# A change to a kernel

A Trainium2 kernel in raw Bass. Each change is traced through the code before it is run; then its result is given, and at the end why.

## The inputs

From the reference program:

~~~python
kernel_name = 'mk_seq_preln_d1_jaxref_r4_9157f5'
~~~

The reference program's inputs, by name, type and shape:

~~~text
L0_attn_hidden_states: float32 [2, 1024, 512]
L0_attn_residual: float32 [2, 512, 512]
L0_attn_W_in: float32 [512, 2368]
L0_attn_conv_w: float32 [1280, 4]
L0_attn_conv_b: float32 [1280]
L0_attn_A_log: float32 [64]
L0_attn_D: float32 [64]
L0_attn_dt_bias: float32 [64]
L0_attn_norm_w: float32 [1024]
L0_attn_W_out: float32 [1024, 512]
L0_attn_mup_vector: float32 [2368]
L0_ffn_gate_w: float32 [1408, 512]
L0_ffn_up_w: float32 [1408, 512]
L0_ffn_down_w: float32 [512, 1408]
L0_ffn_gate_s: float32 [1408]
L0_ffn_up_s: float32 [1408]
L0_ffn_down_s: float32 [512]
~~~

## The kernel

This version passes the check below. Parts that the changes do not touch are left out, as marked.

~~~python
import concourse.bass as bass
from concourse import mybir
from contextlib import ExitStack
import numpy as np
F32 = mybir.dt.float32
F32R = mybir.dt.float32r
ACT = mybir.ActivationFunctionType
ALU = mybir.AluOpType
P = 128
BATCH, LEN, HID = 2, 1024, 512
D_SSM, STATE, HEADS, TAPS = 1024, 128, 64, 4
HEAD = D_SSM // HEADS
INTER = 1408
EPS = 1e-5
BLOCKS = LEN // P
TOK = BATCH * P
KT = HID // P
ZT = D_SSM // P
CT = ZT + 2
PT = ZT + CT + 1
COLS = PT * P
GROUPS = 8
GH = HEADS // GROUPS
RING = 4
EVENTS = 10
PIECES = EVENTS + ZT // 2
DT_AT = 2 * D_SSM + 2 * STATE
AHEAD = 1
LOGN = 12
C_MUP, C_CW, C_CB, C_D, C_NW, C_DTB, C_ALOG = 0, PT, PT + 4 * CT, PT + 5 * CT, PT + 5 * CT + ZT, PT + 5 * CT + 2 * ZT, PT + 5 * CT + 2 * ZT + 1
C_N = C_ALOG + 1
MT = INTER // P
BT = 512
NB = BATCH * LEN // BT
TT = BT // P
def log1p_coefficients():
    k = np.arange(LOGN)
    nodes = 0.5 + 0.5 * np.cos(np.pi * (2 * k + 1) / (2 * LOGN))
    cheb = np.polynomial.chebyshev.Chebyshev.fit(nodes, np.log1p(nodes) / nodes, LOGN - 1, domain=[0, 1])
    return [float(c) for c in cheb.convert(kind=np.polynomial.Polynomial, domain=[-1, 1], window=[-1, 1]).coef]
def mixer_phase(nc, x, w_in, w_out, packed, decay_dram, x1_dram):
    with ExitStack() as ctx:
        def sb(name, shape, dt=F32):
            return ctx.enter_context(nc.sbuf_tensor(name, shape, dt))
        def sem(name):
            return ctx.enter_context(nc.semaphore(name))
        win_hi, win_lo = sb("win_hi", [P, KT, COLS], F32R), sb("win_lo", [P, KT, COLS], F32R)
        wout_hi, wout_lo = sb("wout_hi", [P, ZT, HID], F32R), sb("wout_lo", [P, ZT, HID], F32R)
        ring = sb("ring", [P, RING, GH, P])
        eye = sb("eye", [P, GH, P])
        cin = sb("cin", [P, CT, BATCH, P + TAPS - 1])
# ... lines 52 to 77 left out
        def pb(name, banks=1):
            return ctx.enter_context(nc.psum_tensor(name, [P, 512 * banks], F32))
# ... lines 80 to 83 left out
        consts_in = sem("consts_in")
        raw_in = [sem(f"raw_in{n}") for n in range(PIECES)]
        hi_made, lo_made = sem("hi_made"), sem("lo_made")
        zeroed, filled = sem("zeroed"), sem("filled")
        a_made, a_negated = sem("a_made"), sem("a_negated")
# ... lines 89 to 122 left out
        def by_k(t, k):
            return t.rearrange("p (k n) -> p k n", k=k)
# ... lines 125 to 128 left out
        LANDED_X = 6
        def piece(n):
            if n < EVENTS:
                tiles = event_tiles(n)
                cols = slice(tiles[0] * P, (tiles[-1] + 1) * P)
                return win_hi[:, :, cols], win_lo[:, :, cols], by_k(landing[n], KT)
            k = slice(2 * (n - EVENTS), 2 * (n - EVENTS) + 2)
            return wout_hi[:, k, :], wout_lo[:, k, :], by_k(landing[n], 2)
        CONV_ORDER = [ZT, ZT + 1] + list(range(ZT))
        CONV_RUNS = [CONV_ORDER[0:2], CONV_ORDER[2:6], CONV_ORDER[6:10]]
        TAP_AT = {mk: n for n, mk in enumerate((m, k) for run in CONV_RUNS for k in range(1, TAPS) for m in run)}
        N_TAPS = len(TAP_AT)
        eye1 = eye[:, 0, :]
        flat = "p g t -> p (g t)"
        SLOT_USES = GROUPS // RING
        POOL_MIXES = GROUPS - 1
        def col(at):
            return consts[:, at:at + 1]
        block = ctx.enter_context(nc.Block())
        @block.sync
        def _(sp):
            sp.dma_start(xin[:], x_by_block[0]).then_inc(x_in, 16)
            sp.dma_start(consts[:], packed).then_inc(consts_in, 16)
            for n in range(PIECES):
                raw = piece(n)[2]
                if n == 0:
                    for half in range(2):
                        sp.dma_start(raw[:, :, half * HEADS:(half + 1) * HEADS],
                                     w_in_t[:, :, DT_AT:DT_AT + HEADS]).then_inc(raw_in[n], 16)
                elif n < EVENTS:
                    at = event_tiles(n)[0] * P
                    sp.dma_start(raw, w_in_t[:, :, at:at + 2 * P]).then_inc(raw_in[n], 16)
                else:
                    k = 2 * (n - EVENTS)
                    sp.dma_start(raw, w_out_t[:, k:k + 2, :]).then_inc(raw_in[n], 16)
            def store_decay(j):
                sp.wait_ge(decay_cut, 2 * j + 2)
                for b in range(BATCH):
                    sp.dma_start(decay_dram[bass.ds(j, 1), b, :, :].rearrange("a h t -> (a h) t"),
                                 decay[0:HEADS, b * P:(b + 1) * P]).then_inc(decay_out, 16)
            def load_decays(i, b, g, opening=False):
                if not opening:
                    sp.wait_ge(ring_free, GROUPS * (2 * i + b) + g - RING + 1)
                src = decay_dram[bass.ds(i, 1), b, g * GH:(g + 1) * GH, :].rearrange("a h t -> a (h t)")
                sp.dma_start(ring[:, g % RING, :, :].rearrange(flat),
                             src.to_broadcast([P, GH * P])).then_inc(ring_in[g % RING], 16)
            def load_res(i, b, first):
                if not first:
                    sp.wait_ge(x1_out[b], 16 * i)
                sp.dma_start(xres[:, b, :], x_by_block[bass.ds(i, 1), :, b, :].rearrange("a p h -> (a p) h")).then_inc(xres_in[b], 16)
            def body(i, first, last):
                if not last:
                    sp.wait_ge(xn_turned, 2 * i + 2)
                    sp.dma_start(xin[:], x_by_block[bass.ds(i + 1, 1)].rearrange("a p b h -> (a p) b h")).then_inc(x_in, 16)
                for g in range(RING, GROUPS):
                    load_decays(i, 0, g)
                load_res(i, 0, first)
                for g in range(RING):
                    load_decays(i, 1, g)
                if not last:
                    store_decay(i + 1)
                for g in range(RING, GROUPS):
                    load_decays(i, 1, g)
                load_res(i, 1, first)
                if not last:
                    sp.wait_ge(decay_out, 32 * i + 64)
                    for g in range(RING):
                        load_decays(i + 1, 0, g)
            sp.wait_ge(lo_made, LANDED_X)
            store_decay(0)
            sp.wait_ge(decay_out, 32)
            for g in range(RING):
                load_decays(0, 0, g, opening=True)
            body(0, True, False)
            with sp.Fori(1, BLOCKS - 1) as i:
                body(i, False, False)
            body(BLOCKS - 1, False, True)
        @block.gpsimd
        def _(pool):
# ... lines 208 to 217 left out
            def norm_scale(j):
                pool.wait_ge(moments_made, 2 * j + 2)
                pool.tensor_tensor(spread[:], moments[:, :, 1], eps[:], ALU.add).then_inc(eps_added, 1)
                pool.wait_ge(eps_added, j + 1)
                pool.tensor_tensor(rstd[:], spread[:], minus_half[:], ALU.pow).then_inc(rstd_made, 1)
# ... lines 223 to 226 left out
            pool.tensor_scalar(neg_a[:], neg_a[:], -1.0, None, ALU.mult).then_inc(a_negated, 1)
            pool.wait_ge(lo_made, PIECES)
            pool.memset(xpad[:], 0.0).then_inc(zeroed, 1)
            pool.memset(state[:], 0.0).then_inc(zeroed, 1)
# ... lines 231 to 237 left out
            def fade_state(i, b):
                pool.wait_ge(whole_kept, 2 * i + b + 1)
                pool.wait_ge(carry_made, 2 * i + b + 1)
                s = state[:, b, :].rearrange("p (h d) -> p h d", h=HEADS)
                pool.tensor_tensor(s, s, whole[:, b, :].unsqueeze(2).to_broadcast([P, HEADS, HEAD]),
                                   ALU.mult).then_inc(state_faded, 1)
# ... lines 244 to 250 left out
            def rms_scale(c, b):
                pool.wait_ge(gvar_made, c + 1)
                pool.tensor_tensor(gvar[:, b:b + 1], gvar[:, b:b + 1], eps[:, 0:1], ALU.add).then_inc(gvar_eps, 1)
                pool.wait_ge(gvar_eps, c + 1)
                pool.tensor_tensor(rs[:, b:b + 1], gvar[:, b:b + 1], minus_half[:, 0:1], ALU.pow).then_inc(rs_made, 1)
            def body(i, first, last):
                for b in range(BATCH):
                    prev = 2 * i + b - 1
                    opening = first and b == 0
                    for g in range(RING):
                        mix(i, b, g)
                        if g == 1 and b == 0 and not last:
                            norm_scale(i + 1)
                    if not last:
                        fade_state(i, b)
                    if not opening:
                        square_sum(prev)
                    for g in range(RING, POOL_MIXES):
                        mix(i, b, g)
                        if g == RING + 1 and not opening:
                            rms_scale(prev, 1 - b)
            body(0, True, False)
            with pool.Fori(1, BLOCKS - 1) as i:
                body(i, False, False)
            body(BLOCKS - 1, False, True)
            square_sum(2 * BLOCKS - 1)
            rms_scale(2 * BLOCKS - 1, 1)
        @block.scalar
        def _(act):
            act.wait_ge(consts_in, 16)
            act.activation(neg_a[:], col(C_ALOG), ACT.Exp).then_inc(a_made, 1)
            def weight_hi(n):
                act.wait_ge(raw_in[n], 32 if n == 0 else 16)
                hi, lo, raw = piece(n)
                if n < EVENTS:
                    act.activation(hi, raw, ACT.Copy).then_inc(hi_made, 1)
                    return
                for k in range(2):
                    made = act.activation(hi[:, k, :], raw[:, k, :], ACT.Copy, scale=col(C_NW + 2 * (n - EVENTS) + k))
                made.then_inc(hi_made, 1)
            def norm_hi(j, b):
                act.wait_ge(xn_turned, 2 * j + b + 1)
                act.activation(xn_hi[:, :, b * P:(b + 1) * P], ps_proj[b][:].rearrange("p (k t) -> p k t", k=KT),
                               ACT.Copy).then_inc(xn_hi_made, 1)
            def evacuate(j, e):
                act.wait_ge(projected, EVENTS * j + e + 1)
# ... lines 297 to 315 left out
            def make_decay(j):
                act.wait_ge(dt_made, j + 1)
                act.wait_ge(decay_out, 32 * j)
                act.wait_ge(run_made, j)
                act.activation(decay[:], dt_run[:], ACT.Exp, scale=neg_a[:]).then_inc(decay_made, 1)
# ... lines 321 to 332 left out
            def conv_silu(j, run):
                for m in CONV_RUNS[run]:
                    act.wait_ge(tap_made, N_TAPS * j + TAP_AT[m, TAPS - 1] + 1)
                    act.activation(cx[:, m, :, :], cx[:, m, :, :], ACT.Silu).then_inc(conv_made, 1)
            def keep_halo(j):
                act.wait_ge(tap_made, N_TAPS * (j + 1))
                act.activation(cin[:, :, :, 0:TAPS - 1], cin[:, :, :, P:], ACT.Copy).then_inc(halo_kept, 1)
            def keep_tok(i, b):
                act.wait_ge(tok_turned, 2 * i + b + 1)
                act.activation(tok[:, b, :], ps_tok[:, 0:3 * P], ACT.Copy).then_inc(tok_kept, 1)
            def keep_whole(i, b, first):
                act.wait_ge(whole_made, 2 * i + b + 1)
                if not first:
                    act.wait_ge(state_faded, 2 * i + b - 1)
                act.activation(whole[:, b, :], ps_whole, ACT.Copy).then_inc(whole_kept, 1)
            def make_skip(i, b):
                act.wait_ge(conv_made, CT * (i + 1))
                act.wait_ge(y_made, 2 * i + b)
                for m in range(ZT):
                    made = act.activation(skip[:, m, :], cx[:, m, b, :], ACT.Copy, scale=col(C_D + m))
                made.then_inc(skip_made, 1)
            def gate_hi(c):
                act.wait_ge(gate_made, c + 1)
                act.wait_ge(out_made, c)
                act.activation(g_hi[:], gated[:], ACT.Copy).then_inc(g_hi_made, 1)
            def square(c):
                act.wait_ge(g_split, c + 1)
                act.activation(gated[:], gated[:], ACT.Square).then_inc(squared, 1)
            def mean_square(c, b):
                act.wait_ge(ss_made, c + 1)
                act.wait_ge(rs_made, c)
                act.activation(gvar[:, b:b + 1], ps_ss, ACT.Copy, scale=1.0 / D_SSM).then_inc(gvar_made, 1)
            def store_x1(i, b, c):
                act.wait_ge(x1_made, c + 1)
                act.dma_start(x1_by_block[bass.ds(i, 1), :, b, :].rearrange("a p h -> (a p) h"),
                              xres[:, b, :]).then_inc(x1_out[b], 16)
            def body(i, first, last):
                c = 2 * i
                keep_tok(i, 0)
                if not first:
                    gate_hi(c - 1)
                evacuate(i, 6)
                make_skip(i, 0)
                evacuate(i, 7)
                if not first:
                    square(c - 1)
                keep_whole(i, 0, first)
                evacuate(i, 8)
                evacuate(i, 9)
                if not first:
                    mean_square(c - 1, 1)
                if not last:
                    norm_hi(i + 1, 0)
                    norm_hi(i + 1, 1)
                    evacuate(i + 1, 0)
                    evacuate(i + 1, 1)
                if not first:
                    store_x1(i - 1, 1, c - 1)
                keep_tok(i, 1)
                gate_hi(c)
                if not last:
                    evacuate(i + 1, 2)
                make_skip(i, 1)
                if not last:
                    evacuate(i + 1, 3)
                square(c)
                keep_whole(i, 1, first)
                if not last:
                    make_decay(i + 1)
                    first_taps(i + 1, 0)
                    first_taps(i + 1, 1)
                    evacuate(i + 1, 4)
                    evacuate(i + 1, 5)
                    first_taps(i + 1, 2)
                mean_square(c, 0)
                if not last:
                    for run in range(3):
                        conv_silu(i + 1, run)
                    keep_halo(i + 1)
                store_x1(i, 0, c)
# ... lines 413 to 429 left out
            keep_halo(0)
            act.wait_ge(lo_made, PIECES)
            body(0, True, False)
            with act.Fori(1, BLOCKS - 1) as i:
# ... lines 434 to 443 left out
        def _(dve):
            def weight_lo(n):
                dve.wait_ge(hi_made, n + 1)
                hi, lo, raw = piece(n)
                if n < EVENTS:
                    dve.tensor_tensor(lo, raw, hi, ALU.subtract).then_inc(lo_made, 1)
                    return
                for k in range(2):
                    made = dve.scalar_tensor_tensor(lo[:, k, :], raw[:, k, :], col(C_NW + 2 * (n - EVENTS) + k),
                                                    hi[:, k, :], ALU.mult, ALU.subtract)
                made.then_inc(lo_made, 1)
            def norm_stats(j):
                dve.wait_ge(x_in, 16 * j + 16)
# ... lines 457 to 462 left out
            def normalise(j):
                dve.wait_ge(rstd_made, j + 1)
                for b in range(BATCH):
                    dve.tensor_scalar(xin[:, b, :], xin[:, b, :], moments[:, b, 0:1], rstd[:, b:b + 1],
                                      ALU.subtract, ALU.mult).then_inc(xn_made, 1)
            def norm_lo(j, b):
                dve.wait_ge(xn_hi_made, 2 * j + b + 1)
                t = slice(b * P, (b + 1) * P)
                dve.tensor_tensor(xn_lo[:, :, t], ps_proj[b][:].rearrange("p (k t) -> p k t", k=KT), xn_hi[:, :, t],
                                  ALU.subtract).then_inc(xn_split, 1)
            def softplus(j):
                dve.wait_ge(dt_exp, j + 1)
# ... lines 475 to 501 left out
            PAIR = HEADS // 2
            def xpad_half(odd):
                at = odd * 3 * HEAD
                return by_pair[:, :, at:at + HEAD]
            def pick(by_head, odd):
                v = by_head.rearrange("p (q o) -> p q o", o=2)[:, :, odd:odd + 1]
                return v.to_broadcast([P, PAIR, HEAD])
            def by_head_half(t, odd):
                return t.rearrange("p (q o d) -> p q o d", o=2, d=HEAD)[:, :, odd, :]
# ... lines 511 to 518 left out
            def scale_carry(i, b):
                dve.wait_ge(carry_made, 2 * i + b + 1)
                v = "p (h d) -> p h d"
                run = tok[:, b, P + HEADS:2 * P].unsqueeze(2).to_broadcast([P, HEADS, HEAD])
                dve.tensor_tensor(rows[:].rearrange(v, d=HEAD), ps_x[:].rearrange(v, d=HEAD), run,
                                  ALU.mult).then_inc(carry_scaled, 1)
            def scan(i, b, g):
                dve.wait_ge(ring_in[g % RING], 16 * (SLOT_USES * (2 * i + b) + g // RING + 1))
                slot = ring[:, g % RING, :, :].rearrange(flat)
                dve.tensor_tensor_scan(slot, slot, eye[:].rearrange(flat), 0.0, ALU.mult, ALU.add).then_inc(scanned, 1)
            def keep_end(i, b, g):
                dve.wait_ge(scanned, GROUPS * (2 * i + b) + g + 1)
                dve.tensor_copy(to_end[:, g * GH:(g + 1) * GH], ring[:, g % RING, :, P - 1]).then_inc(end_kept, 1)
            def mix(i, b, g):
                c = 2 * i + b
                slot = ring[:, g % RING, :, :]
                dve.wait_ge(end_kept, GROUPS * c + g + 1)
                dve.tensor_tensor(slot, slot, tok[:, b, 2 * P:].unsqueeze(1).to_broadcast([P, GH, P]),
                                  ALU.mult).then_inc(mixed, 1)
# ... lines 538 to 544 left out
            def update_state(c, b):
                dve.wait_ge(update_made, c + 1)
                dve.wait_ge(state_faded, c + 1)
                dve.tensor_tensor(state[:, b, :], state[:, b, :], ps_x[:], ALU.add).then_inc(state_made, 1)
            def make_y(c):
                dve.wait_ge(ring_free, GROUPS * (c + 1))
                dve.wait_ge(skip_made, c + 1)
                dve.wait_ge(ss_made, c)
                dve.tensor_tensor(gated[:].rearrange("p m t -> p (m t)"), skip[:].rearrange("p m t -> p (m t)"), ps_y[:],
                                  ALU.add).then_inc(y_made, 1)
            def gate(i, b, c):
                dve.wait_ge(y_made, c + 1)
                dve.wait_ge(evacuated, EVENTS * i + EVENTS)
                dve.tensor_tensor(gated[:], gated[:], sz[:, :, b, :], ALU.mult).then_inc(gate_made, 1)
            def gate_lo(c):
                dve.wait_ge(g_hi_made, c + 1)
                dve.tensor_tensor(g_lo[:], gated[:], g_hi[:], ALU.subtract).then_inc(g_split, 1)
            def make_x1(i, b, c):
                dve.wait_ge(out_made, c + 1)
# ... lines 564 to 567 left out
            def turn_over(i, b, before, faded):
# ... lines 569 to 573 left out
                if before:
                    make_y(prev)
                    gate(*before, prev)
                    if faded:
                        update_state(prev, before[1])
# ... lines 579 to 584 left out
                keep_end(i, b, 3)
            def body(i, first, last):
                turn_over(i, 0, None if first else (i - 1, 1), True)
                if not last:
                    norm_stats(i + 1)
                scale_carry(i, 0)
                if not last:
                    normalise(i + 1)
                scan(i, 0, 4)
                keep_end(i, 0, 4)
                scan(i, 0, 5)
                keep_end(i, 0, 5)
                if not last:
                    norm_lo(i + 1, 0)
                    norm_lo(i + 1, 1)
                for g in range(6, GROUPS):
                    scan(i, 0, g)
                    keep_end(i, 0, g)
                if not first:
                    make_x1(i - 1, 1, 2 * i - 1)
                for g in range(POOL_MIXES, GROUPS):
                    mix(i, 0, g)
                make_xw(i, 0)
                turn_over(i, 1, (i, 0), not last)
                scale_carry(i, 1)
                if not last:
                    softplus(i + 1)
                    conv_taps(i + 1, 0)
                    cut_decay(i + 1)
                scan(i, 1, 4)
                keep_end(i, 1, 4)
                if not last:
                    conv_taps(i + 1, 1)
                scan(i, 1, 5)
                keep_end(i, 1, 5)
                scan(i, 1, 6)
                keep_end(i, 1, 6)
                if not last:
                    conv_taps(i + 1, 2)
                scan(i, 1, 7)
                keep_end(i, 1, 7)
                make_x1(i, 0, 2 * i)
                for g in range(POOL_MIXES, GROUPS):
                    mix(i, 1, g)
                if not last:
                    make_xw(i, 1)
            norm_stats(0)
            normalise(0)
            weight_lo(0)
            weight_lo(1)
            weight_lo(2)
            norm_lo(0, 0)
            norm_lo(0, 1)
            for n in range(3, 6):
                weight_lo(n)
            softplus(0)
            dve.wait_ge(filled, 2)
# ... lines 642 to 644 left out
            for n in range(6, PIECES):
                weight_lo(n)
            dve.wait_ge(zeroed, 9)
            body(0, True, False)
            with dve.Fori(1, BLOCKS - 1) as i:
                body(i, False, False)
            body(BLOCKS - 1, False, True)
            c = 2 * BLOCKS - 1
            make_y(c)
            gate(BLOCKS - 1, 1, c)
            gate_lo(c)
            make_x1(BLOCKS - 1, 1, c)
        @block.tensor
        def _(pe):
# ... lines 659 to 665 left out
            def project(j, e):
                if e < 2:
                    pe.wait_ge(xn_split, 2 * j + 2)
                else:
                    pe.wait_ge(evacuated, EVENTS * j + e - 1)
                for half, m in enumerate(event_tiles(e)):
# ... lines 672 to 678 left out
            def turn_tok(i, b, opening=False):
# ... lines 680 to 686 left out
                pe.transpose(ps_tok[:, P:2 * P], dt_run[:, b * P:(b + 1) * P], eye1)
                pe.matmul(ps_tok[:, 2 * P:3 * P], cx[:, ZT, b, :], cx[:, ZT + 1, b, :], start=True, stop=True).then_inc(tok_turned, 1)
            def turn_x(i, b, updated):
                pe.wait_ge(conv_made, CT * (i + 1))
                if updated:
                    pe.wait_ge(state_made, 2 * i + b)
                else:
                    pe.wait_ge(carry_scaled, 2 * i + b)
                for m in range(ZT):
                    made = pe.transpose(ps_x[:, m * P:(m + 1) * P], cx[:, m, b, :], eye1)
                made.then_inc(x_turned, 1)
            def carry(i, b):
                pe.wait_ge(xpad_made, 2 * (2 * i + b) + 2)
                for h in range(2):
                    made = pe.matmul(ps_x[:, h * 512:(h + 1) * 512], cx[:, ZT + 1, b, :],
                                     state[:, b, h * 512:(h + 1) * 512], start=True, stop=True)
                made.then_inc(carry_made, 1)
            def whole_decay(i, b):
                pe.wait_ge(tok_kept, 2 * i + b + 1)
                pe.matmul(ps_whole, last_row[:], tok[:, b, P + HEADS:2 * P], start=True, stop=True).then_inc(whole_made, 1)
            def add_carry(i, b):
                c = 2 * i + b
                pe.wait_ge(carry_scaled, c + 1)
                pe.wait_ge(y_made, c)
                for m in range(ZT):
                    made = pe.matmul(ps_y[:, m * P:(m + 1) * P], rows[:, m * P:(m + 1) * P], eye1,
                                     start=(m % 4 == 0), stop=False, skip_group_check=True)
                made.then_inc(carry_added, 1)
            def group(i, b, g):
                c = 2 * i + b
                if g < POOL_MIXES:
                    pe.wait_ge(mixed_pool, POOL_MIXES * c + g + 1)
                else:
                    pe.wait_ge(mixed, (GROUPS - POOL_MIXES) * c + g - POOL_MIXES + 1)
                for q in range(2):
                    for pair in range(GH // 2):
                        h = 2 * pair + q
                        made = pe.matmul(ps_y[32 * pair:32 * pair + 32, g * P:(g + 1) * P], xpad[:, g * GH + h, :],
                                         ring[:, g % RING, h, :], start=False, stop=(q == 1), skip_group_check=True)
                made.then_inc(ring_free, 1)
            def update(c, b):
                pe.wait_ge(xw_made, 2 * c + 2)
                for h in range(2):
                    made = pe.matmul(ps_x[:, h * 512:(h + 1) * 512], tok[:, b, 0:P], rows[:, h * 512:(h + 1) * 512],
                                     start=True, stop=True)
                made.then_inc(update_made, 1)
            def project_out(c):
# ... lines 734 to 740 left out
            def sum_squares(c):
                pe.wait_ge(sq_summed, c + 1)
                if not (isinstance(c, int) and c == 2 * BLOCKS - 1):
                    pe.wait_ge(whole_kept, c + 2)
                pe.matmul(ps_ss, gated[:, 0, :], ones[:], start=True, stop=True).then_inc(ss_made, 1)
            def body(i, first, last):
                c = 2 * i
                turn_tok(i, 0, first)
                if not first:
                    update(c - 1, 1)
                project(i, 6)
                turn_x(i, 0, True)
                project(i, 7)
                carry(i, 0)
                whole_decay(i, 0)
                add_carry(i, 0)
                group(i, 0, 0)
                group(i, 0, 1)
                project(i, 8)
                group(i, 0, 2)
                project(i, 9)
                group(i, 0, 3)
                if not first:
                    sum_squares(c - 1)
                if not last:
                    turn_xn(i + 1, 0)
                    turn_xn(i + 1, 1)
                if not first:
                    project_out(c - 1)
                group(i, 0, 4)
                if not last:
                    project(i + 1, 0)
                group(i, 0, 5)
                if not last:
                    project(i + 1, 1)
                group(i, 0, 6)
                group(i, 0, 7)
                turn_tok(i, 1)
                if not last:
                    update(c, 0)
                    project(i + 1, 2)
                turn_x(i, 1, not last)
                if not last:
                    project(i + 1, 3)
                carry(i, 1)
                whole_decay(i, 1)
                add_carry(i, 1)
                group(i, 1, 0)
                group(i, 1, 1)
                if not last:
                    project(i + 1, 4)
                group(i, 1, 2)
                if not last:
                    project(i + 1, 5)
                group(i, 1, 3)
                sum_squares(c)
                group(i, 1, 4)
                project_out(c)
                for g in range(5, GROUPS):
                    group(i, 1, g)
            pe.wait_ge(filled, 1)
            turn_xn(0, 0, True)
            turn_xn(0, 1, True)
            for e in range(6):
                pe.wait_ge(lo_made, e + 1)
                project(0, e)
            pe.wait_ge(filled, 2)
            pe.wait_ge(lo_made, PIECES)
            body(0, True, False)
            with pe.Fori(1, BLOCKS - 1) as i:
                body(i, False, False)
            body(BLOCKS - 1, False, True)
            c = 2 * BLOCKS - 1
            sum_squares(c)
            project_out(c)
def mlp_phase(nc, x1_dram, gate_w, up_w, down_w, packed, down_s, out):
    with ExitStack() as ctx:
        def sb(name, shape, dt=F32):
            return ctx.enter_context(nc.sbuf_tensor(name, shape, dt))
        def sem(name):
            return ctx.enter_context(nc.semaphore(name))
        up = {"gate": (sb("wg_hi", [P, KT, INTER], F32R), sb("wg_lo", [P, KT, INTER], F32R)),
              "up": (sb("wu_hi", [P, KT, INTER], F32R), sb("wu_lo", [P, KT, INTER], F32R))}
        wd_hi, wd_lo = sb("wd_hi", [P, MT, HID], F32R), sb("wd_lo", [P, MT, HID], F32R)
        h_hi, h_lo = sb("h_hi", [P, MT, BT], F32R), sb("h_lo", [P, MT, BT], F32R)
        xn_hi, xn_lo = sb("x1n_hi", [P, KT, BT], F32R), sb("x1n_lo", [P, KT, BT], F32R)
        xin = sb("x1_in_sb", [P, TT, HID])
        res = sb("res", [P, 2, HID])
        silu_g, hidden = sb("silu_g", [P, 2, BT]), sb("hidden", [P, 2, BT])
        raw = sb("raw", [P, 2, BT])
        scale_d = sb("scale_d", [P, HID])
        scales = sb("scales", [P, 2 * MT])
        eye = sb("eye2", [P, P])
        minus_half, eps = sb("minus_half2", [P, TT]), sb("eps2", [P, TT])
        stats, moments = sb("stats2", [P, TT, 6]), sb("moments2", [P, TT, 2])
        spread, rstd = sb("spread2", [P, TT]), sb("rstd2", [P, TT])
        pb = [ctx.enter_context(nc.psum_tensor(f"pb{n}", [P, BT], F32)) for n in range(8)]
        ps_g, ps_u, ps_t, ps_o = pb[0:2], pb[2:4], pb[4:6], pb[6:8]
        raw_in = [sem("raw_in0"), sem("raw_in1")]
        hi_made, lo_made = sem("whi_made"), sem("wlo_made")
        scales_in, x_in, res_in, stored = sem("scales_in"), sem("x1_in"), [sem("res_in0"), sem("res_in1")], [sem("stored0"), sem("stored1")]
        zeroed, filled = sem("zeroed2"), sem("filled2")
        stats_made, stats_seen, moments_made, eps_added, rstd_made = sem("stats2_made"), sem("stats2_seen"), sem("moments2_made"), sem("eps2_added"), sem("rstd2_made")
        xn_made, turned, xhi_made, split = sem("x1n_made"), sem("x1n_turned"), sem("x1n_hi_made"), sem("x1n_split")
        gu_made, silu_made, hidden_made, hhi_made, h_split = sem("gu_made"), sem("silu_made"), sem("hidden_made"), sem("hhi_made"), sem("h_split")
        down_made, down_scaled, out_ready = sem("down_made"), sem("down_scaled"), sem("out_ready")
        tokens = x1_dram.rearrange("b l h -> (b l) h")
        x_by_block = tokens.rearrange("(j t p) h -> j p t h", t=TT, p=P)
        out_by_block = out.rearrange("b l h -> (b l) h").rearrange("(j t p) h -> j p t h", t=TT, p=P)
        gate_t, up_t = gate_w.rearrange("(k p) n -> p k n", p=P), up_w.rearrange("(k p) n -> p k n", p=P)
        down_t = down_w.rearrange("(m p) n -> p m n", p=P)
        pieces = [(kind, m) for m in range(MT) for kind in ("gate", "up")] + [("down", m) for m in range(MT)]
        def piece(n, part):
            kind, m = pieces[n]
            r = raw[:, n % 2, :]
            if kind == "down":
                return (wd_hi, wd_lo)[part][:, m, :], r
            return up[kind][part][:, :, m * P:(m + 1) * P], r.rearrange("p (k n) -> p k n", k=KT)
        def t_cols(t):
            return slice(t * P, (t + 1) * P)
        block = ctx.enter_context(nc.Block())
        @block.sync
        def _(sp):
            def load_x(j):
                sp.dma_start(xin[:], x_by_block[bass.ds(j, 1)].rearrange("a p t h -> (a p) t h")).then_inc(x_in, 16)
            for free in stored:
                sp.sem_inc(free, AHEAD)
            load_x(0)
            sp.dma_start(scales[:], packed).then_inc(scales_in, 16)
            sp.dma_start(scale_d[:], down_s.to_broadcast([P, HID])).then_inc(scales_in, 16)
            for n, (kind, m) in enumerate(pieces):
                if n >= 2:
                    sp.wait_ge(lo_made, n - 1)
                src = down_t[:, m, :] if kind == "down" else (gate_t if kind == "gate" else up_t)[:, :, m * P:(m + 1) * P]
                sp.dma_start(piece(n, 0)[1], src).then_inc(raw_in[n % 2], 16)
            def body(j, last):
                for t in range(TT):
                    if t == 1 and not last:
                        sp.wait_ge(turned, TT * j + TT)
                        load_x(j + 1)
                    sp.wait_ge(stored[t % 2], AHEAD + 16 * (2 * j + t // 2))
                    sp.dma_start(res[:, t % 2, :], x_by_block[bass.ds(j, 1), :, t, :].rearrange("a p h -> (a p) h")).then_inc(res_in[t % 2], 16)
                    if t >= 1:
                        store(j, t - 1)
                store(j, TT - 1)
            def store(j, t):
                sp.wait_ge(out_ready, AHEAD + TT * j + t + 1)
                sp.dma_start(out_by_block[bass.ds(j, 1), :, t, :].rearrange("a p h -> (a p) h"), res[:, t % 2, :]).then_inc(stored[t % 2], 16)
            with sp.Fori(0, NB - 1) as j:
                body(j, False)
            body(NB - 1, True)
            for n in range(2):
                sp.wait_ge(stored[n], AHEAD + 16 * 2 * NB)
        @block.gpsimd
        def _(pool):
            pool.sem_inc(out_ready, AHEAD)
            pool.memset(minus_half[:], -0.5).then_inc(zeroed, 1)
            pool.memset(eps[:], EPS).then_inc(zeroed, 1)
            pool.memset(eye[:], 0.0).then_inc(zeroed, 1)
            pool.wait_ge(zeroed, 3)
            pool.affine_select(out=eye[:], in_=eye[:], compare_op=ALU.not_equal, fill=1.0, base=0,
                               pattern=[[-1, P]], channel_multiplier=1).then_inc(filled, 1)
            def norm_scale(j):
                pool.wait_ge(moments_made, TT * j + TT)
                pool.tensor_tensor(spread[:], moments[:, :, 1], eps[:], ALU.add).then_inc(eps_added, 1)
                pool.wait_ge(eps_added, j + 1)
                pool.tensor_tensor(rstd[:], spread[:], minus_half[:], ALU.pow).then_inc(rstd_made, 1)
            def body(j, last):
                if not last:
                    norm_scale(j + 1)
                for t in range(TT):
                    pool.wait_ge(down_scaled, AHEAD + TT * j + t + 1)
                    pool.wait_ge(res_in[t % 2], 16 * (2 * j + t // 2 + 1))
                    pool.tensor_tensor(res[:, t % 2, :], res[:, t % 2, :], hidden[:, t % 2, :], ALU.add).then_inc(out_ready, 1)
            norm_scale(0)
            for n in range(len(pieces)):
                pool.wait_ge(raw_in[n % 2], 16 * (n // 2 + 1))
                hi, r = piece(n, 0)
                pool.tensor_copy(hi, r).then_inc(hi_made, 1)
                pool.wait_ge(hi_made, n + 1)
                pool.tensor_tensor(piece(n, 1)[0], r, hi, ALU.subtract).then_inc(lo_made, 1)
            with pool.Fori(0, NB - 1) as j:
                body(j, False)
            body(NB - 1, True)
        @block.scalar
        def _(act):
            def norm_hi(j, t):
                act.wait_ge(turned, TT * j + t + 1)
                act.activation(xn_hi[:, :, t_cols(t)], ps_t[t % 2][:].rearrange("p (k t) -> p k t", k=KT), ACT.Copy).then_inc(xhi_made, 1)
            def body(j, last):
                for m in range(MT):
                    n = MT * j + m
                    act.wait_ge(gu_made, n + 1)
                    if m >= 2:
                        act.wait_ge(hidden_made, AHEAD + n - 1)
                    else:
                        act.wait_ge(hidden_made, AHEAD + MT * j)
                    act.activation(silu_g[:, m % 2, :], ps_g[m % 2][:], ACT.Silu, scale=scales[:, m:m + 1]).then_inc(silu_made, 1)
                    act.wait_ge(hidden_made, AHEAD + n + 1)
                    act.activation(h_hi[:, m, :], hidden[:, m % 2, :], ACT.Copy).then_inc(hhi_made, 1)
                if not last:
                    for t in range(TT):
                        norm_hi(j + 1, t)
            act.wait_ge(scales_in, 32)
            for t in range(TT):
                norm_hi(0, t)
            with act.Fori(0, NB - 1) as j:
                body(j, False)
            body(NB - 1, True)
        @block.vector
        def _(dve):
            def norm(j):
                dve.wait_ge(x_in, 16 * j + 16)
                for t in range(TT):
                    dve.bn_stats(stats[:, t, :], xin[:, t, :]).then_inc(stats_made, 1)
                dve.wait_ge(stats_made, TT * j + TT)
                dve.sem_inc(stats_seen, 1)
                for t in range(TT):
                    dve.bn_aggr(moments[:, t, :], stats[:, t, :]).then_inc(moments_made, 1)
            def normalise(j):
                dve.wait_ge(rstd_made, j + 1)
                for t in range(TT):
                    dve.tensor_scalar(xin[:, t, :], xin[:, t, :], moments[:, t, 0:1], rstd[:, t:t + 1],
                                      ALU.subtract, ALU.mult).then_inc(xn_made, 1)
            def norm_lo(j, t):
                dve.wait_ge(xhi_made, TT * j + t + 1)
                dve.tensor_tensor(xn_lo[:, :, t_cols(t)], ps_t[t % 2][:].rearrange("p (k t) -> p k t", k=KT),
                                  xn_hi[:, :, t_cols(t)], ALU.subtract).then_inc(split, 1)
            def scale_down(j, t):
                dve.wait_ge(down_made, TT * j + t + 1)
                if t >= 2:
                    dve.wait_ge(out_ready, AHEAD + TT * j + t - 1)
                dve.tensor_tensor(hidden[:, t % 2, :], ps_o[t % 2][:], scale_d[:], ALU.mult).then_inc(down_scaled, 1)
            def body(j, last):
                for m in range(MT):
                    n = MT * j + m
                    dve.wait_ge(silu_made, n + 1)
                    if m >= 2:
                        dve.wait_ge(h_split, n - 1)
                    else:
                        dve.wait_ge(out_ready, AHEAD + TT * j)
                    dve.scalar_tensor_tensor(hidden[:, m % 2, :], ps_u[m % 2][:], scales[:, MT + m:MT + m + 1],
                                             silu_g[:, m % 2, :], ALU.mult, ALU.mult).then_inc(hidden_made, 1)
                    dve.wait_ge(hhi_made, n + 1)
                    dve.tensor_tensor(h_lo[:, m, :], hidden[:, m % 2, :], h_hi[:, m, :], ALU.subtract).then_inc(h_split, 1)
                    if m == 2 and not last:
                        norm(j + 1)
                    if m == 5 and not last:
                        normalise(j + 1)
                dve.wait_ge(h_split, MT * j + MT)
                scale_down(j, 0)
                scale_down(j, 1)
                if not last:
                    for t in range(TT):
                        norm_lo(j + 1, t)
                scale_down(j, 2)
                scale_down(j, 3)
            for free in (hidden_made, down_scaled):
                dve.sem_inc(free, AHEAD)
            norm(0)
            normalise(0)
            for t in range(TT):
                norm_lo(0, t)
            with dve.Fori(0, NB - 1) as j:
                body(j, False)
            body(NB - 1, True)
        @block.tensor
        def _(pe):
            def turn(j, t):
                pe.wait_ge(xn_made, TT * j + t + 1)
                if t >= 2:
                    pe.wait_ge(split, TT * j + t - 1)
                for k in range(KT):
                    made = pe.transpose(ps_t[t % 2][:, k * P:(k + 1) * P], xin[:, t, k * P:(k + 1) * P], eye[:])
                made.then_inc(turned, 1)
            def product(out_ps, w, cols):
                hi, lo = w
                for k in range(KT):
                    pe.matmul(out_ps, hi[:, k, cols], xn_hi[:, k, :], start=(k == 0), stop=False)
                    pe.matmul(out_ps, hi[:, k, cols], xn_lo[:, k, :], start=False, stop=False)
                    made = pe.matmul(out_ps, lo[:, k, cols], xn_hi[:, k, :], start=False, stop=(k == KT - 1))
                return made
            def down(j, t):
                if t >= 2:
                    pe.wait_ge(down_scaled, AHEAD + TT * j + t - 1)
                else:
                    pe.wait_ge(down_scaled, AHEAD + TT * j)
                for m in range(MT):
                    pe.matmul(ps_o[t % 2][:], h_hi[:, m, t_cols(t)], wd_hi[:, m, :], start=(m == 0), stop=False)
                    pe.matmul(ps_o[t % 2][:], h_hi[:, m, t_cols(t)], wd_lo[:, m, :], start=False, stop=False)
                    made = pe.matmul(ps_o[t % 2][:], h_lo[:, m, t_cols(t)], wd_hi[:, m, :], start=False, stop=(m == MT - 1))
                made.then_inc(down_made, 1)
            def body(j, last):
                pe.wait_ge(split, TT * j + TT)
                for m in range(MT):
                    n = MT * j + m
                    pe.wait_ge(lo_made, 2 * m + 2)
                    if m >= 2:
                        pe.wait_ge(hidden_made, AHEAD + n - 1)
                    else:
                        pe.wait_ge(hidden_made, AHEAD + MT * j)
                    product(ps_g[m % 2][:], up["gate"], slice(m * P, (m + 1) * P))
                    product(ps_u[m % 2][:], up["up"], slice(m * P, (m + 1) * P)).then_inc(gu_made, 1)
                pe.wait_ge(lo_made, len(pieces))
                pe.wait_ge(h_split, MT * j + MT)
                down(j, 0)
                down(j, 1)
                if not last:
                    for t in range(TT):
                        turn(j + 1, t)
                down(j, 2)
                down(j, 3)
            pe.wait_ge(filled, 1)
            for t in range(TT):
                turn(0, t)
            with pe.Fori(0, NB - 1) as j:
                body(j, False)
            body(NB - 1, True)
def kernel(**inputs):
    import concourse.bacc as bacc
    from concourse.bass_utils import run_bass_kernel_spmd
    a = {name: np.ascontiguousarray(v) for name, v in inputs.items()}
    A, M = "L0_attn_", "L0_ffn_"
    def by_tile(v, width=P):
        return v.reshape(-1, width).T
    mup = a[A + "mup_vector"]
    dt_at = 2 * D_SSM + 2 * STATE
    twice = lambda v: np.concatenate([v, v]).reshape(P, 1)
    mixer_consts = np.concatenate([
        by_tile(mup[:dt_at]), twice(mup[dt_at:]),
        a[A + "conv_w"].reshape(CT, P, TAPS).transpose(1, 0, 2).reshape(P, CT * TAPS),
        by_tile(a[A + "conv_b"]), by_tile(np.repeat(a[A + "D"], HEAD)), by_tile(a[A + "norm_w"]),
        twice(a[A + "dt_bias"]), twice(a[A + "A_log"])], axis=1)
    mlp_scales = np.concatenate([by_tile(a[M + "gate_s"]), by_tile(a[M + "up_s"])], axis=1)
    arrays = {
        "x": a[A + "hidden_states"], "w_in": a[A + "W_in"], "w_out": a[A + "W_out"], "mixer_consts": mixer_consts,
        "gate_w": a[M + "gate_w"].T, "up_w": a[M + "up_w"].T, "down_w": a[M + "down_w"].T,
        "mlp_scales": mlp_scales, "down_s": a[M + "down_s"].reshape(1, HID),
    }
    arrays = {name: np.ascontiguousarray(v) for name, v in arrays.items()}
    nc = bacc.Bacc("TRN2", target_bir_lowering=False, num_devices=1, dynamic_dma_scratch_size=2048)
    d = {name: nc.dram_tensor(name, v.shape, mybir.dt.from_np(v.dtype), kind="ExternalInput").ap() for name, v in arrays.items()}
    out = nc.dram_tensor("out", (BATCH, LEN, HID), F32, kind="ExternalOutput").ap()
    decay_dram = nc.dram_tensor("decay_dram", (BLOCKS, BATCH, HEADS, P), F32, kind="Internal").ap()
    x1_dram = nc.dram_tensor("x1_dram", (BATCH, LEN, HID), F32, kind="Internal").ap()
    mixer_phase(nc, d["x"], d["w_in"], d["w_out"], d["mixer_consts"], decay_dram, x1_dram)
    mlp_phase(nc, x1_dram, d["gate_w"], d["up_w"], d["down_w"], d["mlp_scales"], d["down_s"], out)
    r = run_bass_kernel_spmd(nc, [arrays], core_ids=[0])
    return r.results[0]["out"]
~~~

## The check

Each version is built for the chip and then run in the instruction-level simulator with its race detector on. The run must end, and the outputs must be finite and agree with the reference within bounds. A version can fail by a data race, a semaphore race, a deadlock, NaN or inf, wrong values, a read of memory that it has not written, or a refusal by the build. The simulator fills memory that was never written with NaN and refuses most reads of bytes that still belong to an earlier tile.

## Change 1, to the kernel above

~~~diff
--- before.py
+++ after.py
@@ -33,6 +33,7 @@
 BT = 512
 NB = BATCH * LEN // BT
 TT = BT // P
+RAW_SLOTS = 3
 def log1p_coefficients():
     k = np.arange(LOGN)
     nodes = 0.5 + 0.5 * np.cos(np.pi * (2 * k + 1) / (2 * LOGN))
@@ -827,7 +828,7 @@
         xin = sb("x1_in_sb", [P, TT, HID])
         res = sb("res", [P, 2, HID])
         silu_g, hidden = sb("silu_g", [P, 2, BT]), sb("hidden", [P, 2, BT])
-        raw = sb("raw", [P, 2, BT])
+        raw = sb("raw", [P, RAW_SLOTS, BT])
         scale_d = sb("scale_d", [P, HID])
         scales = sb("scales", [P, 2 * MT])
         eye = sb("eye2", [P, P])
@@ -836,7 +837,7 @@
         spread, rstd = sb("spread2", [P, TT]), sb("rstd2", [P, TT])
         pb = [ctx.enter_context(nc.psum_tensor(f"pb{n}", [P, BT], F32)) for n in range(8)]
         ps_g, ps_u, ps_t, ps_o = pb[0:2], pb[2:4], pb[4:6], pb[6:8]
-        raw_in = [sem("raw_in0"), sem("raw_in1")]
+        raw_in = [sem(f"wraw_in{n}") for n in range(RAW_SLOTS)]
         hi_made, lo_made = sem("whi_made"), sem("wlo_made")
         scales_in, x_in, res_in, stored = sem("scales_in"), sem("x1_in"), [sem("res_in0"), sem("res_in1")], [sem("stored0"), sem("stored1")]
         zeroed, filled = sem("zeroed2"), sem("filled2")
@@ -849,10 +850,16 @@
         out_by_block = out.rearrange("b l h -> (b l) h").rearrange("(j t p) h -> j p t h", t=TT, p=P)
         gate_t, up_t = gate_w.rearrange("(k p) n -> p k n", p=P), up_w.rearrange("(k p) n -> p k n", p=P)
         down_t = down_w.rearrange("(m p) n -> p m n", p=P)
-        pieces = [(kind, m) for m in range(MT) for kind in ("gate", "up")] + [("down", m) for m in range(MT)]
+        pieces = [("gate", 0), ("up", 0), ("gate", 1), ("up", 1)]
+        ahead = len(pieces)
+        with_tile = []
+        for m in range(MT):
+            more = [("gate", m + 2), ("up", m + 2)] if m + 2 < MT else []
+            with_tile.append(range(len(pieces), len(pieces) + len(more) + 1))
+            pieces += more + [("down", m)]
         def piece(n, part):
             kind, m = pieces[n]
-            r = raw[:, n % 2, :]
+            r = raw[:, n % RAW_SLOTS, :]
             if kind == "down":
                 return (wd_hi, wd_lo)[part][:, m, :], r
             return up[kind][part][:, :, m * P:(m + 1) * P], r.rearrange("p (k n) -> p k n", k=KT)
@@ -869,13 +876,16 @@
             sp.dma_start(scales[:], packed).then_inc(scales_in, 16)
             sp.dma_start(scale_d[:], down_s.to_broadcast([P, HID])).then_inc(scales_in, 16)
             for n, (kind, m) in enumerate(pieces):
-                if n >= 2:
-                    sp.wait_ge(lo_made, n - 1)
+                if n == 2 * ahead:
+                    sp.wait_ge(turned, TT)
+                    load_x(1)
+                if n >= RAW_SLOTS:
+                    sp.wait_ge(lo_made, n - RAW_SLOTS + 1)
                 src = down_t[:, m, :] if kind == "down" else (gate_t if kind == "gate" else up_t)[:, :, m * P:(m + 1) * P]
-                sp.dma_start(piece(n, 0)[1], src).then_inc(raw_in[n % 2], 16)
-            def body(j, last):
+                sp.dma_start(piece(n, 0)[1], src).then_inc(raw_in[n % RAW_SLOTS], 16)
+            def body(j, first, last):
                 for t in range(TT):
-                    if t == 1 and not last:
+                    if t == 1 and not (first or last):
                         sp.wait_ge(turned, TT * j + TT)
                         load_x(j + 1)
                     sp.wait_ge(stored[t % 2], AHEAD + 16 * (2 * j + t // 2))
@@ -886,9 +896,10 @@
             def store(j, t):
                 sp.wait_ge(out_ready, AHEAD + TT * j + t + 1)
                 sp.dma_start(out_by_block[bass.ds(j, 1), :, t, :].rearrange("a p h -> (a p) h"), res[:, t % 2, :]).then_inc(stored[t % 2], 16)
-            with sp.Fori(0, NB - 1) as j:
-                body(j, False)
-            body(NB - 1, True)
+            body(0, True, False)
+            with sp.Fori(1, NB - 1) as j:
+                body(j, False, False)
+            body(NB - 1, False, True)
             for n in range(2):
                 sp.wait_ge(stored[n], AHEAD + 16 * 2 * NB)
         @block.gpsimd
@@ -913,23 +924,24 @@
                     pool.wait_ge(res_in[t % 2], 16 * (2 * j + t // 2 + 1))
                     pool.tensor_tensor(res[:, t % 2, :], res[:, t % 2, :], hidden[:, t % 2, :], ALU.add).then_inc(out_ready, 1)
             norm_scale(0)
-            for n in range(len(pieces)):
-                pool.wait_ge(raw_in[n % 2], 16 * (n // 2 + 1))
-                hi, r = piece(n, 0)
-                pool.tensor_copy(hi, r).then_inc(hi_made, 1)
-                pool.wait_ge(hi_made, n + 1)
-                pool.tensor_tensor(piece(n, 1)[0], r, hi, ALU.subtract).then_inc(lo_made, 1)
             with pool.Fori(0, NB - 1) as j:
                 body(j, False)
             body(NB - 1, True)
         @block.scalar
         def _(act):
+            def weight_hi(n):
+                act.wait_ge(raw_in[n % RAW_SLOTS], 16 * (n // RAW_SLOTS + 1))
+                hi, r = piece(n, 0)
+                act.activation(hi, r, ACT.Copy).then_inc(hi_made, 1)
             def norm_hi(j, t):
                 act.wait_ge(turned, TT * j + t + 1)
                 act.activation(xn_hi[:, :, t_cols(t)], ps_t[t % 2][:].rearrange("p (k t) -> p k t", k=KT), ACT.Copy).then_inc(xhi_made, 1)
-            def body(j, last):
+            def body(j, first, last):
                 for m in range(MT):
                     n = MT * j + m
+                    if first:
+                        for w in with_tile[m]:
+                            weight_hi(w)
                     act.wait_ge(gu_made, n + 1)
                     if m >= 2:
                         act.wait_ge(hidden_made, AHEAD + n - 1)
@@ -941,12 +953,15 @@
                 if not last:
                     for t in range(TT):
                         norm_hi(j + 1, t)
+            for n in range(ahead):
+                weight_hi(n)
             act.wait_ge(scales_in, 32)
             for t in range(TT):
                 norm_hi(0, t)
-            with act.Fori(0, NB - 1) as j:
-                body(j, False)
-            body(NB - 1, True)
+            body(0, True, False)
+            with act.Fori(1, NB - 1) as j:
+                body(j, False, False)
+            body(NB - 1, False, True)
         @block.vector
         def _(dve):
             def norm(j):
@@ -971,9 +986,16 @@
                 if t >= 2:
                     dve.wait_ge(out_ready, AHEAD + TT * j + t - 1)
                 dve.tensor_tensor(hidden[:, t % 2, :], ps_o[t % 2][:], scale_d[:], ALU.mult).then_inc(down_scaled, 1)
-            def body(j, last):
+            def weight_lo(n):
+                dve.wait_ge(hi_made, n + 1)
+                lo, r = piece(n, 1)
+                dve.tensor_tensor(lo, r, piece(n, 0)[0], ALU.subtract).then_inc(lo_made, 1)
+            def body(j, first, last):
                 for m in range(MT):
                     n = MT * j + m
+                    if first:
+                        for w in with_tile[m]:
+                            weight_lo(w)
                     dve.wait_ge(silu_made, n + 1)
                     if m >= 2:
                         dve.wait_ge(h_split, n - 1)
@@ -999,11 +1021,14 @@
                 dve.sem_inc(free, AHEAD)
             norm(0)
             normalise(0)
+            for n in range(ahead):
+                weight_lo(n)
             for t in range(TT):
                 norm_lo(0, t)
-            with dve.Fori(0, NB - 1) as j:
-                body(j, False)
-            body(NB - 1, True)
+            body(0, True, False)
+            with dve.Fori(1, NB - 1) as j:
+                body(j, False, False)
+            body(NB - 1, False, True)
         @block.tensor
         def _(pe):
             def turn(j, t):
@@ -1030,18 +1055,20 @@
                     pe.matmul(ps_o[t % 2][:], h_hi[:, m, t_cols(t)], wd_lo[:, m, :], start=False, stop=False)
                     made = pe.matmul(ps_o[t % 2][:], h_lo[:, m, t_cols(t)], wd_hi[:, m, :], start=False, stop=(m == MT - 1))
                 made.then_inc(down_made, 1)
-            def body(j, last):
+            def body(j, first, last):
                 pe.wait_ge(split, TT * j + TT)
                 for m in range(MT):
                     n = MT * j + m
-                    pe.wait_ge(lo_made, 2 * m + 2)
+                    if first:
+                        pe.wait_ge(lo_made, pieces.index(("up", m)) + 1)
                     if m >= 2:
                         pe.wait_ge(hidden_made, AHEAD + n - 1)
                     else:
                         pe.wait_ge(hidden_made, AHEAD + MT * j)
                     product(ps_g[m % 2][:], up["gate"], slice(m * P, (m + 1) * P))
                     product(ps_u[m % 2][:], up["up"], slice(m * P, (m + 1) * P)).then_inc(gu_made, 1)
-                pe.wait_ge(lo_made, len(pieces))
+                if first:
+                    pe.wait_ge(lo_made, len(pieces))
                 pe.wait_ge(h_split, MT * j + MT)
                 down(j, 0)
                 down(j, 1)
@@ -1053,9 +1080,10 @@
             pe.wait_ge(filled, 1)
             for t in range(TT):
                 turn(0, t)
-            with pe.Fori(0, NB - 1) as j:
-                body(j, False)
-            body(NB - 1, True)
+            body(0, True, False)
+            with pe.Fori(1, NB - 1) as j:
+                body(j, False, False)
+            body(NB - 1, False, True)
 def kernel(**inputs):
     import concourse.bacc as bacc
     from concourse.bass_utils import run_bass_kernel_spmd
~~~

### Trace

1. The hunks in order.
 - `RAW_SLOTS = 3` is added.
 - `raw` grows from two to three slots of 512 fp32.
 - `raw_in` becomes three semaphores named `wraw_in0..2`.
 - `pieces` is reordered, `ahead` and `with_tile` are new, and `piece` indexes by `n % RAW_SLOTS`.
 - SP: `load_x(1)` moves into the weight loop at `n == 2 * ahead`, the reuse wait becomes `n - RAW_SLOTS + 1`, and body(0) is peeled without its own `load_x`.
 - Pool: the weight loop goes.
 - ACT: `weight_hi` appears, run four times up front and then per tile of body(0).
 - DVE: `weight_lo` likewise.
 - PE: the `lo_made` waits are only in body(0), with new thresholds.
 - ACT, DVE and PE peel j = 0 and loop over 1..2.

2. Space, in bytes per partition of the MLP phase.
 - Six weight tensors of 22528 make 135168. `h_hi` and `h_lo` add 45056, giving 180224.
 - The `x1n` pair adds 16384, giving 196608. `xin` adds 8192, giving 204800. `res` adds 4096, giving 208896.
 - `silu_g` and `hidden` add 8192, giving 217088. `raw` is now 6144, giving 223232. `scale_d` adds 2048, giving 225280.
 - Scales 88, eye 512, `minus_half` and `eps` 32, stats 96, moments 32, `spread` and `rstd` 32 give 226072.
 - The Trainium skill's SBUF page puts the active partition at 224 KiB, 229376. The code sets `dynamic_dma_scratch_size=2048`, leaving about 222 KiB. The margin is about 1,200, and rounding the small tensors up to 32 bytes costs about 72. It fits, if narrowly.

3. The piece table.
 - Indices 0..3 are g0, u0, g1, u1. m=0 adds g2, u2, d0 as 4, 5, 6. m=1 adds 7, 8, 9. m=2 adds 10, 11, 12. m=8 adds g10, u10, d8 as 28, 29, 30. m=9 adds d9 as 31, and m=10 adds d10 as 32.
 - The range length `len(more) + 1` is three, then one for the last two. The total is 33, the same set as before, and each index is split once.

4. Does a raw slot get overwritten while being read?
 - SP before piece n waits `lo_made >= n - 2`, so pieces 0..n-3 are split. For n=3 it waits 1, which is piece 0 in slot 0. For n=17 it waits 15, which covers piece 14 in slot 2. For n=32 it waits 30, which covers piece 29, also slot 2.
 - `weight_lo` increments only after reading `raw`, and it waited `hi_made >= n + 1`, so ACT's read of the slot is complete too. Both readers are covered by that one wait.

5. Can a slot semaphore be met by the wrong DMA?
 - ACT waits `16 * (n // RAW_SLOTS + 1)`: n=0 waits 16 on slot 0, n=3 waits 32, n=32 waits 176 on slot 2.
 - DMA n+3 on that semaphore is issued only after piece n has gone through hi and lo, hence after ACT's wait on n. Only one DMA is in flight per semaphore, so 16s cannot mix. The Trainium skill's DMA page warns of exactly that sharing; the reuse wait rules it out.

6. Are the new operands legal, and is the split right?
 - ACT reads fp32 `raw` in SBUF and writes F32R `hi` with `ACT.Copy`. The mixer's `activation(hi, raw, ACT.Copy)` has that form with the same dtypes.
 - DVE computes `lo = raw - hi` on SBUF tensors, the first then `raw`, the second F32R, as in the mixer's `weight_lo`. Shapes are [128,4,128] or [128,512] on all operands.
 - `hi` rounds and `lo` carries the remainder, so the values keep their meaning.

7. Startup order, tested for a cycle.
 - DVE: norm(0), normalise(0), lo 0..3, then `norm_lo(0, t)`. ACT: hi 0..3, the `scales_in` wait, then `norm_hi(0, t)`.
 - hi 3 needs DMA 3, which needs lo 0, which needs normalise(0), which needs Pool's rstd. Pool's norm_scale(0) needs only DVE's moments and its own constants, so that chain has no ACT in it.
 - PE's turn(0,2) waits `split >= 1`, from norm_lo(0,0), which follows lo 3 and norm_hi(0,0). turn(0,0) and turn(0,1) need only `filled` and `xn_made`. No cycle.

8. SP at n=8 waits `turned >= 4`.
 - By then pieces 0..7 are issued; piece 7 needed `lo_made >= 5`, which DVE reaches in body(0), m=0, after norm_lo(0,3). `turned` is therefore already 4.
 - load_x(1) overwrites `xin` after all sixteen transposes of block 0; those in turn followed the normalise writes. DVE's earlier reads precede `xn_made`. The wait closes it.

9. Does norm(1) get its block?
 - DVE at m=2 has split up to index 12, so piece 8 has been issued and load_x(1) before it. `x_in >= 32` will come.
 - Later loads: body(1) issues load_x(2) after `turned >= 8`, body(2) issues load_x(3), and the last issues none. body(0) issues none because of `not (first or last)`. Four blocks, each loaded once.

10. The body(0) interleave.
 - m=0: ACT does hi 4, 5, 6, then `gu_made >= 1`. DVE does lo 4, 5, 6, then `silu_made >= 1`. PE needs `split >= 4` and `lo_made >= 2`; both are met with no tile-0 result.
 - DMA 6 needs `lo_made >= 4`, given by startup.
 - m=2: PE waits `lo_made >= 6` (u2 is 5), produced in DVE's m=0, and `hidden_made >= 2`. m=3 waits 9, produced at m=1. m=10 waits 30 (u10 is 29), produced at m=8. Each is two tiles ahead.
 - ACT's hi for tile m+1 comes after `hidden_made` of tile m, which DVE issues without lo of m+1. DVE's lo of m+1 follows `hhi_made` of tile m. The two engines alternate consistently.

11. Does PE read every weight after it is written?
 - The gate index is always below the up index, so the up threshold covers both. `lo_made` implies `hi_made` through DVE's wait.
 - `pe.wait_ge(lo_made, len(pieces))` asks 33 before down(0,0). DVE reaches 33 at m=10 before its own silu wait, needing nothing from `down`. Later trips drop the waits, but weights are never rewritten, so the one in body(0) holds for them.

12. Removing Pool's loop.
 - It held waits on `raw_in` and `hi_made` only. norm_scale(1) now starts sooner, but waits `moments_made >= 8`.
 - bn_aggr(1), which rewrites `moments`, follows `x_in >= 32`, which follows `turned >= 4` and therefore normalise(0). Pool's rewrite of `rstd` follows the same chain.

13. SP's res loads now start after piece 32, which needs `lo_made >= 30` at DVE's m=8. Nothing DVE or ACT does before `scale_down` needs `res`. `dve.wait_ge(out_ready, AHEAD)` is met by Pool's initial increment.

14. Lines left out belong to the mixer phase, which this diff does not alter. The riskiest new access is the DMA refill of a raw slot read by two engines, closed by `sp.wait_ge(lo_made, n - RAW_SLOTS + 1)` together with `dve.wait_ge(hi_made, n + 1)`. The remaining doubt is the roughly 1.2 KiB space margin. No fault follows from the printed lines, and a pass is expected.

Verdict before the run: it passes the check (chance of passing: 90 in 100).

### Result

The version passed the check.

## Why change 1 passed

A near version deadlocked:

~~~text
DeadlockException: Deadlock detected!
simulate(): machine quiescent with 14 timeline(s) still parked — deadlock:
  Core 0: SP waits for DVE, DVE waits for SP.
  The program has branches, so an instruction said to be still to come may never run.
  Core 0: SP is stuck at I-3837 (DMACopy, kernel.py:882): wlo_made (Sem189) is 13 and must be >= 14. DVE I-4418 (TensorTensor, kernel.py:988) would add 1, but comes 9 instructions after I-4407, where DVE is stuck; 19 more instructions would add to it.
  Core 0: DVE is stuck at I-4407 (BNS
~~~

From that version to this one:

~~~diff
--- before.py
+++ after.py
@@ -877,11 +877,14 @@
             sp.dma_start(scale_d[:], down_s.to_broadcast([P, HID])).then_inc(scales_in, 16)
             for n, (kind, m) in enumerate(pieces):
+                if n == 2 * ahead:
+                    sp.wait_ge(turned, TT)
+                    load_x(1)
                 if n >= RAW_SLOTS:
                     sp.wait_ge(lo_made, n - RAW_SLOTS + 1)
                 src = down_t[:, m, :] if kind == "down" else (gate_t if kind == "gate" else up_t)[:, :, m * P:(m + 1) * P]
                 sp.dma_start(piece(n, 0)[1], src).then_inc(raw_in[n % RAW_SLOTS], 16)
-            def body(j, last):
+            def body(j, first, last):
                 for t in range(TT):
-                    if t == 1 and not last:
+                    if t == 1 and not (first or last):
                         sp.wait_ge(turned, TT * j + TT)
                         load_x(j + 1)
@@ -894,7 +897,8 @@
                 sp.wait_ge(out_ready, AHEAD + TT * j + t + 1)
                 sp.dma_start(out_by_block[bass.ds(j, 1), :, t, :].rearrange("a p h -> (a p) h"), res[:, t % 2, :]).then_inc(stored[t % 2], 16)
-            with sp.Fori(0, NB - 1) as j:
-                body(j, False)
-            body(NB - 1, True)
+            body(0, True, False)
+            with sp.Fori(1, NB - 1) as j:
+                body(j, False, False)
+            body(NB - 1, False, True)
             for n in range(2):
                 sp.wait_ge(stored[n], AHEAD + 16 * 2 * NB)
~~~

The riskiest point is the handover of `xin` to block 1 while weights are still streaming. DVE now splits weights inside body(0). At m=2 it runs `weight_lo` for 10, 11 and 12, and then `norm(j + 1)` waits `x_in` for 32, which only `load_x(1)` can supply. SP must therefore issue that load before it needs any split that DVE makes after m=2.

The code settles this. At `if n == 2 * ahead`, which is n=8, SP issues `load_x(1)` before piece 8, while DVE's m=2 splits reach piece 12. The guard `sp.wait_ge(turned, TT)` keeps the load behind block 0's transposes, and `not (first or last)` stops a second load in body(0).

The near version has no load in the weight loop. There `load_x(1)` stands in SP's body, after all 33 pieces. The message shows SP's DMACopy needing `wlo_made` 14 with 13 reached. By `n - RAW_SLOTS + 1` that is n=16, and 13 is pieces 0 to 12. DVE is stuck at I-4407, printed as `BNS` before the text breaks off, likely `bn_stats` of norm(1). One further increment plus "19 more" makes the 20 pieces left. SP waits for DVE and DVE for SP, as the message says.

On a chip. No chip run of this version is shown, and a pass in the simulator leaves that open.

The trace in hindsight. The forecast was right. Step 9 decided it: lo through index 12 at m=2, hence piece 8 and `load_x(1)` already issued, so `x_in` reaches 32. Step 8 closed the reverse danger, the overwrite of `xin`. Step 14 picked the raw-slot refill as the riskiest access, whereas the near version broke at the `xin` load; both were closed. The result settles the doubt over the space margin of about 1,200 bytes, since the build accepted it, and shows that the startup order in step 7 and the interleave in step 10 end under the simulator. No step's conclusion rested on left-out lines.

To carry over. When weight splitting moves from an engine of its own into the first trip of a compute loop, check that the DMA queue issues each load the trip waits for before it stalls on splits that come after that wait.
